# A change to a kernel

A Trainium2 kernel in raw Bass. Each change is traced through the code before it is run; then its result is given, and at the end why.

## The inputs

From the reference program:

~~~python
kernel_name = 'mk_seq_postln_d2_jaxref_r8_c44c4c'
~~~

The reference program's inputs, by name, type and shape:

~~~text
L0_attn_x: float32 [4, 512, 128]
L0_attn_Wq: float32 [128, 512]
L0_attn_Wkv: float32 [128, 1024]
L0_attn_Wout: float32 [512, 128]
L0_attn_lambda_q1: float32 [32]
L0_attn_lambda_k1: float32 [32]
L0_attn_lambda_q2: float32 [32]
L0_attn_lambda_k2: float32 [32]
L0_attn_gamma: float32 [64]
L0_ffn_input_patterns: float32 [1024, 128]
L0_ffn_process_input_weights: float32 [512, 1024]
L0_ffn_process_values: float32 [512, 64]
L0_ffn_output_input_weights: float32 [1024, 64]
L0_ffn_output_patterns: float32 [1024, 128]
L1_attn_W_in: float32 [128, 384]
L1_attn_b_in: float32 [384]
L1_attn_W_out: float32 [128, 128]
L1_attn_b_out: float32 [128]
L1_attn_gamma: float32 [128]
L1_attn_beta: float32 [128]
L1_ffn_router_w: float32 [8, 128]
L1_ffn_w_fc: float32 [8, 512, 128]
L1_ffn_w_proj: float32 [8, 128, 512]
L1_ffn_shared_fc: float32 [512, 128]
L1_ffn_shared_proj: float32 [128, 512]
~~~

## The kernel

This version passes the check below. Parts that the changes do not touch are left out, as marked.

~~~python
from contextlib import ExitStack
import math
import numpy as np
import concourse.bass as bass
from concourse import mybir
F32 = mybir.dt.float32
F16 = mybir.dt.float16
ALU = mybir.AluOpType
ACT = mybir.ActivationFunctionType
AX = mybir.AxisListType
P = 128
D = 128
B = 4
# ... lines 14 to 16 left out
TPB = S // P
# ... lines 18 to 22 left out
LAMBDA_INIT = 0.8 - 0.6 * math.exp(-0.3)
SROWS = 96
PRING = 16
N_IN, N_PROC, N_OUT, D_PV = 1024, 512, 1024, 64
K_IN, K_PROC, K_OUT = N_IN // 8, N_PROC // 8, N_OUT // 8
NE, FF = 8, 512
NX = NE + 1
# ... lines 30 to 32 left out
class Links:
    def __init__(self, eng, sem, base=0):
        self.eng, self.sem, self.base, self.n = eng, sem, base, 0
    def __call__(self, ins):
        self.n += 1
        ins.then_inc(self.sem, 1)
        self.eng.wait_ge(self.sem, self.base + self.n)
class AttnPlan:
    def __init__(self, layer):
# ... lines 42 to 45 left out
        self.scale = self.dh ** -0.5
# ... lines 47 to 65 left out
        assert self.UB % 2 == 0
# ... lines 67 to 89 left out
def attention(nc, M, plan):
    A, L, J, W = plan, plan.layer, plan.J, plan.W
    PS = M.PS
    ctx = ExitStack()
    def sem(name, layer=plan.layer):
        return ctx.enter_context(nc.semaphore(f"l{L}_{name}")) if layer == L else None
    with ctx:
# ... lines 97 to 113 left out
        own = sem("own")
        pool_own = sem("pool_own")
        carried = sem("carried")
# ... lines 117 to 133 left out
        def _(sp):
            def load_xb(b):
                if L == 0:
                    sp.dma_start(M.xb[:], M.xT_dram[:, bass.ds(b * S, S)]).then_inc(xb_in, 16)
                else:
                    sp.dma_start(M.xb[:], M.xT[:, bass.ds(b * S, S)]).then_inc(xb_in, 16)
            def wait(s, value):
                sp.wait_ge(s, value)
                if not isinstance(value, int):
                    sp.sem_inc(carried, 1)
# ... lines 144 to 163 left out
            if L == 0:
                M.load_weights(sp, weights_in)
                for par in range(2):
                    sp.sem_inc(sums_out[par], 1)
# ... lines 168 to 172 left out
            else:
# ... lines 174 to 180 left out
                for g in range(W):
                    sp.sem_inc(stack_in[g], 16 * A.nd)
            max_row(A.NP + A.per_window - 1, 0, 0)
            def batch(b, first, last):
# ... lines 185 to 191 left out
                for w in range(W):
# ... lines 193 to 200 left out
                    if L == 0 and not first and w == 1:
                        for par in range(2):
                            wait(sums_out[par], 1 + 16 * (W // 2 * b))
                        sp.dma_start(M.csum[:], M.sums_dram[bass.ds(b - 1, 1)].rearrange("o g j (a c) -> (o g j a) c", c=64))\
                          .then_inc(csum_in, 16)
                    if L == 0 and not first and w == 2:
                        wait(factors, b)
                        sp.dma_start(M.r_dram[bass.ds(b - 1, 1)].rearrange("o (p c) -> (o p) c", c=64), M.crec[:])\
# ... lines 209 to 211 left out
                        for half in range(2):
                            for j in range(2):
                                src = M.r_dram[bass.ds(b - 1, 1)].rearrange("o (h s j q) -> o j s h q", h=4, s=2, j=2)
                                sp.dma_start(M.rsum[half][64 * j:64 * j + 64], src[:, j, half].broadcast_to([64, 4, S]))\
# ... lines 216 to 230 left out
                    if L == 0:
                        wait(sums_evac, 1 + W * b + w + 1)
                        sp.dma_start(M.sums_dram[bass.ds(b, 1), w].rearrange("a t q -> (a t) q"),
                                     M.sums[w % 2][0:2 * 32:32, :]).then_inc(sums_out[w % 2], 16)
            batch(0, True, False)
            with sp.Fori(1, B - 1) as b:
# ... lines 237 to 242 left out
        def _(pool):
            def wait(s, value):
                pool.wait_ge(s, value)
                if not isinstance(value, int):
                    pool.sem_inc(pool_carried, 1)
            if L == 0:
# ... lines 249 to 251 left out
                pool.sem_inc(divided, 1)
                def batch(b, first, last):
# ... lines 254 to 256 left out
                    for w in range(W):
                        wait(pv_done, A.credit + steps + 4 * (w - 1))
                        wait(exp_done, J * (steps + 4 * w + 2))
                        for j in range(J):
                            a, c = ((4 * w + i) * J + j for i in range(2))
                            ins = nc.gpsimd.tensor_tensor(M.esum[w % 2][:, j, :], M.Pr[:, a % PRING, :],
                                                          M.Pr[:, c % PRING, :], ALU.add)
                        ins.then_inc(pool_own, 1)
# ... lines 265 to 267 left out
                        for j in range(J):
                            c = (4 * w + 2) * J + j
                            ins = nc.gpsimd.tensor_tensor(M.esum[w % 2][:, j, :], M.esum[w % 2][:, j, :],
                                                          M.Pr[:, c % PRING, :], ALU.add)
                        ins.then_inc(added, 1)
                        if first or w < 2:
                            continue
                        for i in (2 * (w - 2), 2 * (w - 2) + 1):
                            hp, kind = i // 3, i % 3
                            o = [M.o[:, half, hp, bass.ds((b - 1) * S, S)] for half in range(2)]
# ... lines 278 to 280 left out
                            if kind < 2:
                                ins = nc.gpsimd.tensor_tensor(o[kind], o[kind], M.rsum[kind][:, hp, :], ALU.mult)
                            else:
                                wait(divided, 1 + 12 * (b - 1) + i)
                                ins = nc.gpsimd.tensor_tensor(o[0], o[0], o[1], ALU.add)
                            ins.then_inc(divided, 1)
                batch(0, True, False)
                with pool.Fori(1, B - 1) as b:
                    batch(b, False, False)
                batch(B - 1, False, True)
            else:
                def turn_q(n):
                    raw = M.raw
                    wait(proj_out, 5 * n + 2)
                    nc.gpsimd.tensor_tensor(M.raw[:, 0, :], M.raw[:, 0, :], M.cos[:], ALU.mult)
                    nc.gpsimd.tensor_tensor(M.raw[:, 1, :], M.raw[:, 1, :], M.sin[:], ALU.mult).then_inc(pool_own, 1)
                    wait(pool_own, 3 * n + 1)
                    nc.gpsimd.tensor_tensor(M.raw[:, 0, :], M.raw[:, 0, :], M.raw[:, 1, :], ALU.add).then_inc(pool_own, 1)
# ... lines 299 to 303 left out
                    nc.gpsimd.tensor_tensor(M.qk[:, 0, 1, 0, :], M.raw[:, 0, :], M.qk[:, 0, 0, 0, :], ALU.subtract)\
                      .then_inc(q_split, 1)
                def take_v(n):
# ... lines 307 to 309 left out
                    nc.gpsimd.tensor_tensor(
# ... lines 311 to 313 left out
                        ALU.add).then_inc(v_next, 1)
# ... lines 315 to 319 left out
                wait(own, 3)
# ... lines 321 to 335 left out
                with pool.Fori(0, B - 1) as b:
                    batch(b, False, False)
                batch(B - 1, False, True)
                nc.gpsimd.tensor_tensor(M.x[:], M.x[:], M.x[:], ALU.add).then_inc(doubled, 1)
                wait(doubled, 1)
                nc.gpsimd.tensor_tensor(M.x[:], M.x[:], M.bo[:].rearrange("p (o d) -> p o d", o=1).broadcast_to([P, NT, D]),
                                        ALU.add)
        @block.tensor
        def _(pe):
            pe.sem_inc(pv_done, A.credit)
# ... lines 346 to 375 left out
            def project(i, nb):
                pe.wait_ge(xb_in, 16 * (nb + 1))
                if i == 0 and not (isinstance(nb, int) and nb == 0):
                    pe.wait_ge(o_evac, 1 + W * (nb - 1))
                if not (isinstance(nb, int) and nb == 0 and i == 0):
                    pe.wait_ge(proj_out, 5 * nb + i)
                if i < 4:
                    w_ = (M.WinR if i % 2 else M.Win)[:, (i // 2) * D:(i // 2 + 1) * D]
                    mm = pe.matmul(PS[:, 7, :], w_, M.xb[:], start=True, stop=True)
                else:
                    for c in range(4):
                        mm = pe.matmul(PS[:, 7, c * D:(c + 1) * D], M.xb[:, c * P:(c + 1) * P], M.Win[:, 2 * D:3 * D],
                                       start=True, stop=True)
                mm.then_inc(proj_ready, 1)
# ... lines 390 to 435 left out
            else:
                for i in range(5):
                    project(i, 0)
# ... lines 439 to 447 left out
            def batch(b, last):
                base = A.U0 + b * A.UB
                for k in range(4 * W):
# ... lines 451 to 470 left out
                    else:
                        for place in range(2):
# ... lines 473 to 479 left out
                            if not last and (w, s, place) in A.proj:
                                project(A.proj[(w, s, place)], b + 1)
                    if turn_due:
                        turn_max(base, turn, (w + 1) % 2, written)
            with pe.Fori(0, B - 1) as b:
# ... lines 485 to 487 left out
        def _(act):
            def exp(k, b, j):
# ... lines 490 to 493 left out
                nc.scalar.activation(M.Pr[:, n % PRING, :], PS[:, 4 + n % 2, :], ACT.Exp, scale=A.scale)\
# ... lines 495 to 501 left out
            def take_projection(i, nb):
# ... lines 503 to 510 left out
                if i < 4:
                    bias = M.bqk[:, (0, 2, 1, 3)[i]:(0, 2, 1, 3)[i] + 1]
                    nc.scalar.activation(M.raw[:, i, :], PS[:, 7, :], ACT.Identity, bias=bias).then_inc(proj_out, 1)
                else:
                    nc.scalar.activation(M.raw[:, i, :], PS[:, 7, :], ACT.Copy).then_inc(proj_out, 1)
            if L == 0:
                act.wait_ge(weights_in, 16 * M.n_l0)
                act.wait_ge(own, 2)
# ... lines 519 to 527 left out
            act.sem_inc(o_evac, 1)
            if L == 0:
                act.sem_inc(sums_evac, 1)
            def batch(b, last):
                base = A.U0 + b * A.UB
                for k in range(4 * W):
# ... lines 534 to 545 left out
                    if s == 3:
                        act.wait_ge(pv_done, A.credit + 4 * W * b + k + 1)
                        if L == 0:
                            nc.scalar.activation(M.o[:, w % 2, w // 2, bass.ds(b * S, S)], PS[:, 6, :], ACT.Copy)\
# ... lines 550 to 552 left out
                        else:
                            nc.scalar.activation(M.o[:, w, bass.ds(b * S, S)], PS[:, A.banks[w % 2], :], ACT.Copy)\
                              .then_inc(o_evac, 1)
            with act.Fori(0, B - 1) as b:
# ... lines 557 to 559 left out
        def _(dve):
# ... lines 561 to 571 left out
            def piece(base, local, name, hi_count):
# ... lines 573 to 577 left out
                else:
                    part = 0 if name[0] == "q" else 2
                    dve.wait_ge(hi_done, hi_count)
                    nc.vector.tensor_tensor(M.qk[:, int(name[1]), part + 1], PS[:, bank:bank + 2, :],
                                            M.qk[:, int(name[1]), part], ALU.subtract).then_inc(sm_free, 1)
            def turn_k(i, n, own0):
                raw = M.raw
                if i == 0:
                    dve.wait_ge(proj_out, 5 * n + 3)
                    nc.vector.tensor_tensor(raw[:, 2, :], raw[:, 2, :], M.cos[:], ALU.mult).then_inc(own, 1)
                elif i == 1:
                    dve.wait_ge(proj_out, 5 * n + 4)
                    nc.vector.tensor_tensor(raw[:, 3, :], raw[:, 3, :], M.sin[:], ALU.mult).then_inc(own, 1)
                elif i == 2:
                    dve.wait_ge(own, own0 + 2)
                    nc.vector.tensor_tensor(raw[:, 2, :], raw[:, 2, :], raw[:, 3, :], ALU.add).then_inc(own, 1)
                elif i == 3:
                    dve.wait_ge(own, own0 + 3)
                    if not (isinstance(n, int) and n == 0):
                        dve.wait_ge(bounce_out[0], 16 * n)
                    nc.vector.tensor_copy(M.qk[:, 0, 2, 0, :], raw[:, 2, :]).then_inc(own, 1)
                else:
                    dve.wait_ge(own, own0 + 4)
                    nc.vector.tensor_tensor(M.qk[:, 0, 3, 0, :], raw[:, 2, :], M.qk[:, 0, 2, 0, :], ALU.subtract)\
# ... lines 602 to 606 left out
            if L == 0:
                link = Links(dve, own)
                dve.wait_ge(weights_in, 16 * M.n_l0)
                link(nc.vector.tensor_tensor(M.lamp[:], M.lam[:].rearrange("p (a b) d -> p a b d", b=2)[:, :, 0, :],
                                             M.lam[:].rearrange("p (a b) d -> p a b d", b=2)[:, :, 1, :], ALU.mult))
                link(nc.vector.tensor_reduce(M.lams[:, 0:2], M.lamp[:], AX.X, ALU.add))
                dve.wait_ge(lam_e, 1)
                link(nc.vector.tensor_tensor(M.lams[:, 4:5], M.lams[:, 3:4], M.lams[:, 2:3], ALU.subtract))
                link(nc.vector.tensor_scalar(M.nlam[:], M.lams[:, 4:5], -LAMBDA_INIT, None, ALU.add))
                link(nc.vector.scalar_tensor_tensor(out=M.sign[:, 0:1], in0=M.sign[:, 2:3], scalar=M.nlam[:, 0:1],
                                                    in1=M.sign[:, 1:2], op0=ALU.mult, op1=ALU.add))
# ... lines 618 to 625 left out
            else:
                nc.vector.memset(M.Vn[:], 0.0).then_inc(own, 1)
                dve.wait_ge(own, 1)
                nc.vector.memset(M.Vn[:].rearrange("p k (h e) -> p k h e", e=32)[:, :, :, DH1], 1.0).then_inc(own, 1)
                dve.wait_ge(own, 2)
                nc.vector.tensor_copy(M.V[:], M.Vn[:]).then_inc(own, 1)
# ... lines 632 to 639 left out
            def batch(b, first, last):
                base = A.U0 + b * A.UB
                hi, ni = 0, 0
                for w in range(W):
                    for s in range(4):
# ... lines 645 to 655 left out
                        if s == 0 and w == 2 and not first:
                            dve.wait_ge(csum_in, 16 * b)
                            nc.vector.reciprocal(M.crec[:], M.csum[:]).then_inc(own, 1)
                            dve.wait_ge(own, 5 + b)
                            nc.vector.tensor_scalar(M.crec[:], M.crec[:], M.sign[:, 0:1], None, ALU.mult).then_inc(factors, 1)
# ... lines 661 to 674 left out
            with dve.Fori(1, B - 1) as b:
# ... lines 676 to 680 left out
def l0_output(nc, M):
    PS = M.PS
# ... lines 683 to 685 left out
    def sem(name):
        return ctx.enter_context(nc.semaphore(f"out0_{name}"))
    with ctx:
# ... lines 689 to 694 left out
        own = sem("own")
# ... lines 696 to 705 left out
        var = sem("var")
        std = sem("std")
# ... lines 708 to 714 left out
        def _(sp):
# ... lines 716 to 723 left out
            for half in range(2):
                for j in range(2):
                    src = M.r_dram[B - 1:B].rearrange("o (h s j q) -> o j s h q", h=4, s=2, j=2)
                    sp.dma_start(M.rsum[half][64 * j:64 * j + 64], src[:, j, half].broadcast_to([64, 4, S])).then_inc(r_in, 16)
# ... lines 728 to 731 left out
        def _(dve):
            link = Links(dve, own)
            dve.wait_ge(csum_in, 16)
            link(nc.vector.reciprocal(M.crec[:], M.csum[:]))
            nc.vector.tensor_scalar(M.crec[:], M.crec[:], M.sign[:, 0:1], None, ALU.mult).then_inc(factors, 1)
            dve.wait_ge(w_in, 16 * 4)
            for h in range(HP):
                ins = nc.vector.tensor_scalar(M.Wout[:, h, :], M.Wout[:, h, :], M.gam0[:, 0:1], 1.0 - LAMBDA_INIT,
                                              ALU.mult, ALU.mult)
            link(ins)
            def invert(b):
                dve.wait_ge(rms, b + 1)
                link(nc.vector.tensor_scalar(M.rmsb[b % 2], M.rmsb[b % 2], EPS_RMS, None, ALU.add))
                nc.vector.reciprocal(M.rmsb[b % 2], M.rmsb[b % 2]).then_inc(inv, 1)
            def norm(b):
                for h in range(HP):
                    o = M.o[:, 0, h, b * S:(b + 1) * S]
                    dve.wait_ge(spr, HP * b + h + 1)
                    nc.vector.tensor_tensor(o, o, PS[:, 2 + h % 2, :], ALU.mult).then_inc(normed, 1)
            def finish(b):
                x = M.x[:, TPB * b:TPB * (b + 1), :]
                dve.wait_ge(y, b + 1)
                link(nc.vector.tensor_tensor(x, x, PS[:, 5, :].rearrange("p (t d) -> p t d", d=D), ALU.add))
                layernorm(nc, dve, link, M, TPB * b, TPB, var, std, b + 1, done=x1)
# ... lines 756 to 758 left out
            nc.vector.tensor_tensor(o[:, 0], o[:, 0], M.rsum[0][:], ALU.mult)
            link(nc.vector.tensor_tensor(o[:, 1], o[:, 1], M.rsum[1][:], ALU.mult))
            nc.vector.tensor_tensor(o[:, 0], o[:, 0], o[:, 1], ALU.add).then_inc(diff, 1)
# ... lines 762 to 770 left out
        def _(act):
# ... lines 772 to 777 left out
            def root(b):
                act.wait_ge(ms, b + 1)
                if b >= 2:
                    act.wait_ge(spr, HP * (b - 1))
                nc.scalar.activation(M.rmsb[b % 2], PS[:, 4, :], ACT.Sqrt).then_inc(rms, 1)
            square(0)
            root(0)
            square(1)
            for b in range(B):
                if b + 1 < B:
                    root(b + 1)
# ... lines 789 to 792 left out
                act.wait_ge(var, b + 1)
                nc.scalar.activation(M.std[:, 0:TPB], M.mv[:, 0:TPB, 1], ACT.Sqrt, bias=M.eps[:, 0:1]).then_inc(std, 1)
# ... lines 795 to 804 left out
        def _(pe):
# ... lines 806 to 821 left out
            def project(b):
                pe.wait_ge(own, 2)
                if b >= 1:
                    pe.wait_ge(yT_c, b)
                for h in range(HP):
                    pe.wait_ge(normed, HP * b + h + 1)
                    mm = pe.matmul(PS[:, 6, :], M.Wout[:, h, :], M.o[:, 0, h, b * S:(b + 1) * S],
                                   start=(h == 0), stop=(h == HP - 1))
                mm.then_inc(yT, 1)
# ... lines 831 to 840 left out
            project(0)
            turn_y(0)
            for b in range(B):
# ... lines 844 to 853 left out
                if b + 1 < B:
                    project(b + 1)
# ... lines 856 to 866 left out
def layernorm(nc, dve, link, M, first, n, var, std, count, out=None, done=None):
# ... lines 868 to 870 left out
    for t in range(n):
        ins = nc.vector.bn_stats(M.stats[:, t, :], src(t))
    link(ins)
    for t in range(n):
        ins = nc.vector.bn_aggr(M.mv[:, t, :], M.stats[:, t, :])
    ins.then_inc(var, 1)
    dve.wait_ge(std, count)
    link(nc.vector.reciprocal(M.rstd[:, 0:n], M.std[:, 0:n]))
    for t in range(n):
        ins = nc.vector.tensor_scalar(out(t), src(t), M.mv[:, t, 0:1], M.rstd[:, t:t + 1], ALU.subtract, ALU.mult)
    if done is None:
        link(ins)
    else:
        ins.then_inc(done, 1)
def ffn(nc, M):
    PS = M.PS
    NTI, NTP, NTO = N_IN // P, N_PROC // P, N_OUT // P
    ctx = ExitStack()
    def sem(name):
        return ctx.enter_context(nc.semaphore(f"ffn_{name}"))
    with ctx:
        sT = sem("sT")
        own = sem("own")
# ... lines 894 to 905 left out
        var = sem("var")
        std = sem("std")
# ... lines 908 to 916 left out
        NC = 2 * NX
# ... lines 918 to 926 left out
        def _(pool):
            nc.gpsimd.memset(M.wscale[:], WSCALE).then_inc(w_sc, 1)
            pool.wait_ge(w_sc, 1)
            for c in range(NC):
# ... lines 931 to 933 left out
                nc.gpsimd.tensor_tensor(M.wtmp[:, c % 2, :], M.wst[:, c % M.NSTAGE, :],
                                        M.wscale[:].broadcast_to([P, 512]), ALU.mult).then_inc(w_sc, 1)
# ... lines 936 to 938 left out
                nc.gpsimd.tensor_tensor(lo, M.wtmp[:, c % 2, :], hi, ALU.subtract).then_inc(w_lo, 1)
            nc.gpsimd.memset(M.Ks[0:SROWS], 0.0)
        @block.tensor
        def _(pe):
# ... lines 943 to 966 left out
            for n in range(NTO):
                mm = pe.matmul(PS[0:B, 3, 0:D], M.colb[:, n * B:(n + 1) * B], M.opat[:, n, :],
# ... lines 969 to 971 left out
            for b in range(B):
                mm = pe.matmul(PS[:, 7, b * D:(b + 1) * D], M.sel[:, b * P:(b + 1) * P], M.res[:], start=True, stop=True)
# ... lines 974 to 982 left out
        def _(act):
# ... lines 984 to 986 left out
            for c in range(NC):
                act.wait_ge(w_in[c % M.NSTAGE], 16 * (c // M.NSTAGE + 1))
                nc.scalar.activation(M.wh[:, c, :], M.wst[:, c % M.NSTAGE, :], ACT.Copy, scale=WSCALE).then_inc(w_hi, 1)
# ... lines 990 to 993 left out
            nc.scalar.activation(M.rowb[:, 0:N_PROC], M.rowa[:, 0:N_PROC], ACT.Exp, bias=M.tops[:, 8:9]).then_inc(pexp, 1)
# ... lines 995 to 1001 left out
            nc.scalar.activation(M.res[:], PS[0:B, 3, 0:D], ACT.Copy).then_inc(res_c, 1)
            for i in range(2 * B):
                act.wait_ge(var, i + 1)
                nc.scalar.activation(M.std[:, 0:TPB], M.mv[:, 0:TPB, 1], ACT.Sqrt, bias=M.eps[:, 0:1]).then_inc(std, 1)
        @block.vector
        def _(dve):
            link = Links(dve, own)
# ... lines 1009 to 1017 left out
            link(nc.vector.tensor_scalar(M.rowa[:], PS[0:B, 4:6, :].rearrange("p a b -> p (a b)"), 1.0 / S, None, ALU.mult))
            link(nc.vector.tensor_copy(M.rowc[:], M.rowa[:]))
            take_top(N_IN, K_IN)
            nc.vector.scalar_tensor_tensor(out=M.rowb[:], in0=M.rowc[:], scalar=MSHIFT, in1=M.rowa[:],
                                           op0=ALU.is_equal, op1=ALU.mult).then_inc(rep, 1)
            dve.wait_ge(lin_g, 1)
            link(nc.vector.tensor_copy(M.rowc[:, 0:N_PROC], M.rowa[:, 0:N_PROC]))
            def negate_max():
                nc.vector.tensor_scalar(M.tops[:, 8:9], M.tops[:, 0:1], -1.0, None, ALU.mult).then_inc(pmax, 1)
            take_top(N_PROC, K_PROC, negate_max)
            dve.wait_ge(pexp, 1)
            link(nc.vector.scalar_tensor_tensor(out=M.rowb[:, 0:N_PROC], in0=M.rowc[:, 0:N_PROC], scalar=MSHIFT,
                                                in1=M.rowb[:, 0:N_PROC], op0=ALU.is_equal, op1=ALU.mult))
            link(nc.vector.tensor_reduce(M.tops[:, 9:10], M.rowb[:, 0:N_PROC], AX.X, ALU.add))
            link(nc.vector.reciprocal(M.tops[:, 10:11], M.tops[:, 9:10]))
            nc.vector.tensor_scalar(M.rowb[:, 0:N_PROC], M.rowb[:, 0:N_PROC], M.tops[:, 10:11], None,
                                    ALU.mult).then_inc(rep, 1)
# ... lines 1035 to 1037 left out
            nc.vector.scalar_tensor_tensor(out=M.rowb[:], in0=M.rowc[:], scalar=MSHIFT, in1=M.rowa[:],
                                           op0=ALU.is_equal, op1=ALU.mult).then_inc(rep, 1)
            dve.wait_ge(spreadb, 1)
            def take_xnT(b):
                dve.wait_ge(xnT, b + 1)
                nc.vector.tensor_scalar(M.xT[:, b * S:(b + 1) * S], PS[:, 4 + b % 2, :], M.gb1[:, 0:1], M.gb1[:, 1:2],
                                        ALU.mult, ALU.add).then_inc(xnT_c, 1)
            for b in range(B):
                x = M.x[:, TPB * b:TPB * (b + 1), :]
                row = PS[:, 7, b * D:(b + 1) * D].rearrange("p (o d) -> p o d", o=1).broadcast_to([P, TPB, D])
                link(nc.vector.tensor_tensor(x, x, row, ALU.add))
                layernorm(nc, dve, link, M, TPB * b, TPB, var, std, 2 * b + 1)
                if b >= 2:
                    dve.wait_ge(xnT, b - 1)
                layernorm(nc, dve, link, M, TPB * b, TPB, var, std, 2 * b + 2, out=lambda t: M.xn[b % 2][:, t, :], done=xn)
# ... lines 1053 to 1055 left out
def l1_output(nc, M):
    PS = M.PS
    ctx = ExitStack()
    def sem(name):
        return ctx.enter_context(nc.semaphore(f"out1_{name}"))
    with ctx:
# ... lines 1062 to 1067 left out
        own = sem("own")
        var = sem("var")
        std = sem("std")
# ... lines 1071 to 1080 left out
        def _(pe):
# ... lines 1082 to 1092 left out
            def project(t):
                pe.wait_ge(cxT_c, t + 1)
                if t >= 2:
                    pe.wait_ge(y_added, t - 1)
                pe.matmul(PS[:, 4 + t % 2, 0:D], M.cxT[t % 2][:], M.Wo1[:], start=True, stop=True).then_inc(y, 1)
# ... lines 1098 to 1109 left out
            for t in range(NT):
# ... lines 1111 to 1113 left out
                project(t)
# ... lines 1115 to 1118 left out
        def _(act):
# ... lines 1120 to 1123 left out
            for t in range(NT):
# ... lines 1125 to 1128 left out
                if t % TPB == TPB - 1:
                    act.wait_ge(var, t // TPB + 1)
                    nc.scalar.activation(M.std[:, 0:TPB], M.mv[:, 0:TPB, 1], ACT.Sqrt, bias=M.eps[:, 0:1]).then_inc(std, 1)
# ... lines 1132 to 1137 left out
        def _(dve):
            link = Links(dve, own)
            def take_lo(b):
                dve.wait_ge(x3T_h, b + 1)
                nc.vector.tensor_tensor(M.xTl[:, b * S:(b + 1) * S], PS[:, 6, :], M.xTh[:, b * S:(b + 1) * S],
                                        ALU.subtract).then_inc(lo, 1)
            for t in range(NT):
                dve.wait_ge(oT, t + 1)
                heads = PS[:, t % 2, :].rearrange("p (h e) -> p h e", e=32)
                link(nc.vector.reciprocal(M.rden[:], heads[:, :, DH1]))
                nc.vector.tensor_tensor(M.cx[t % 2][:].rearrange("p (h e) -> p h e", e=DH1), heads[:, :, 0:DH1],
                                        spread(M.rden[:], DH1), ALU.mult).then_inc(cx, 1)
                dve.wait_ge(y, t + 1)
                nc.vector.tensor_tensor(M.x[:, t, :], M.x[:, t, :], PS[:, 4 + t % 2, 0:D], ALU.add).then_inc(y_added, 1)
                if t % TPB == TPB - 1:
                    b = t // TPB
                    dve.wait_ge(y_added, t + 1)
                    layernorm(nc, dve, link, M, TPB * b, TPB, var, std, b + 1, done=x3)
# ... lines 1156 to 1158 left out
            dve.wait_ge(logit, B)
            lg = PS[:, 7, 0:NT * NE].rearrange("p (t e) -> p t e", e=NE)
            prob, one, two, three = M.rt[:, 0], M.rt1[:, 0], M.rt1[:, 1], M.rt1[:, 2]
            link(nc.vector.tensor_reduce(one, lg, AX.X, ALU.max))
            nc.vector.tensor_tensor(prob, lg, spread(one, NE), ALU.subtract).then_inc(lsub, 1)
            dve.wait_ge(lexp, 1)
            link(nc.vector.tensor_reduce(two, prob, AX.X, ALU.add))
            link(nc.vector.reciprocal(three, two))
            link(nc.vector.tensor_tensor(prob, prob, spread(three, NE), ALU.mult))
            other = prob.rearrange("p t (o e) -> p t o e", o=1).broadcast_to([P, NT, NE, NE])
            mine = prob.rearrange("p t (e o) -> p t e o", o=1).broadcast_to([P, NT, NE, NE])
            tri = M.tri[:].rearrange("p (o e j) -> p o e j", o=1, e=NE).broadcast_to([P, NT, NE, NE])
            nc.vector.tensor_tensor(M.gt[:], other, mine, ALU.is_gt)
            link(nc.vector.tensor_tensor(M.eq[:], other, mine, ALU.is_equal))
            link(nc.vector.tensor_tensor(M.eq[:], M.eq[:], tri, ALU.mult))
            link(nc.vector.tensor_tensor(M.gt[:], M.gt[:], M.eq[:], ALU.add))
            link(nc.vector.tensor_reduce(M.rt[:, 1], M.gt[:], AX.X, ALU.add))
            link(nc.vector.scalar_tensor_tensor(out=M.rt[:, 1], in0=M.rt[:, 1], scalar=1.5, in1=prob,
                                                op0=ALU.is_lt, op1=ALU.mult))
            link(nc.vector.tensor_reduce(one, M.rt[:, 1], AX.X, ALU.add))
            link(nc.vector.tensor_scalar(one, one, 1e-9, None, ALU.max))
            link(nc.vector.reciprocal(two, one))
            link(nc.vector.tensor_scalar(two, two, 1.0 / WSCALE, None, ALU.mult))
            link(nc.vector.memset(M.comb[:], 1.0 / WSCALE))
            link(nc.vector.tensor_tensor(M.comb[:, :, 0:NE], M.rt[:, 1], spread(two, NE), ALU.mult))
def moe(nc, M):
    PS = M.PS
    NF = FF // P
    U = NX * NF
    HB, OB = 3, 3
    ctx = ExitStack()
    def sem(name):
        return ctx.enter_context(nc.semaphore(f"moe_{name}"))
    with ctx:
        h_ready = sem("h_ready")
        h_free = sem("h_free")
        sq_done = sem("sq_done")
        hi_done = sem("hi_done")
        lo_done = sem("lo_done")
        p_done = sem("p_done")
        o_free = sem("o_free")
        own = sem("own")
        var = sem("var")
# ... lines 1202 to 1210 stand in the diff
            def hidden(u, g):
                e, f = u // NF, u % NF
                pe.wait_ge(h_free, U * g + u + 1)
                cols = slice(e * FF + f * P, e * FF + (f + 1) * P)
                xh, xl = M.xTh[:, bass.ds(g * S, S)], M.xTl[:, bass.ds(g * S, S)]
                out = PS[:, u % HB, :]
                pe.matmul(out, M.fch[:, cols], xh, start=True, stop=False)
                pe.matmul(out, M.fch[:, cols], xl, start=False, stop=False)
                pe.matmul(out, M.fcl[:, cols], xh, start=False, stop=True).then_inc(h_ready, 1)
            def project(u, g):
                e, f = u // NF, u % NF
                if f == 0:
                    pe.wait_ge(o_free, NX * g + e + 1)
                pe.wait_ge(lo_done, 2 + U * g + u + 1)
                hh, hl = M.hh[u % 2], M.hl[u % 2]
                for t in range(TPB):
                    out = PS[:, 4 + e % OB, t * D:(t + 1) * D]
                    cols = slice(t * P, (t + 1) * P)
                    w = (e * NF + f) * D
                    pe.matmul(out, hh[:, cols], M.prh[:, w:w + D], start=(f == 0 and t == 0), stop=False,
                              skip_group_check=True)
                    pe.matmul(out, hh[:, cols], M.prl[:, w:w + D], start=False, stop=False, skip_group_check=True)
# ... lines 1233 to 1265 stand in the diff
        @block.vector
# ... lines 1267 to 1316 stand in the diff
    M = Memory()
    M.out_dram = out
    with ExitStack() as ctx:
        def sb(name, shape, dt=F32):
            return ctx.enter_context(nc.sbuf_tensor(name, shape, dt))
        def dram(name, shape, dt=F32):
            return nc.dram_tensor(name, shape, dt, kind="Internal").ap()
        M.PS = ctx.enter_context(nc.psum_tensor("PS", [P, 8, BANK], F32))
        M.sums_dram = dram("sums_scratch", [B, 8, 2, S])
        M.r_dram = dram("r_scratch", [B, 16 * S])
        M.qk0_dram = dram("qk0_scratch", [2, 4, 2 * P, S], F16)
        M.qk_dram = dram("qk_scratch", [4, P, S], F16)
        M.x_dram, M.xT_dram = I["x"], I["xT"]
        M.gamma0_dram, M.Wout_dram, M.blk_dram, M.spread_dram = I["gamma0"], I["Wout"], I["blk"], I["spread"]
        M.x = sb("x_tokens", [P, NT, D])
        M.xT = sb("x_transposed", [P, T])
        M.ident = sb("ident", [P, P])
        M.eps = sb("eps", [P, 1])
        M.stats = sb("stats", [P, TPB, 6])
        M.mv = sb("mv", [P, TPB, 2])
        M.std = sb("std", [P, TPB])
        M.rstd = sb("rstd", [P, TPB])
        M.xb = sb("xb", [P, S])
        M.Qs = sb("q_stack", [SROWS + 1, NQK, S], F16)
        M.Ks = sb("k_stack", [SROWS + 1, NQK, S], F16)
        M.Pr = sb("exp_ring", [P, PRING, S])
        M.qk = sb("qk_parts", [P, 2, 4, 2, S], F16)
        M.V = sb("V", [P, 4, 512])
        M.Vn = sb("V_next", [P, 4, 512])
        M.negm = sb("neg_max", [P, 2, 16])
        M.mrow = [sb(f"max_row{i}", [16, P], F16) for i in range(2)]
        M.ones = sb("ones", [P, 32])
        M.actsum = sb("actsum", [P, N_IN // P, B])
        M.ffn_in = ctx.enter_context(nc.semaphore("ffn_in"))
        M.piwT = M.qk[:].rearrange("p h a b c -> p (h a b c)").bitcast(F32).rearrange("p (n c) -> p n c", c=N_PROC)
        with ExitStack() as l0:
            def sb0(name, shape, dt=F32):
                return l0.enter_context(nc.sbuf_tensor(name, shape, dt))
            M.o = sb0("o0", [P, 2, H0 // 2, T])
            M.Wq = sb0("Wq", [P, 512])
            M.Wkv = sb0("Wkv", [P, 1024])
            M.sums = [sb0(f"sums{i}", [P, S]) for i in range(2)]
            M.esum = [sb0(f"exp_sums{i}", [P, 2, S]) for i in range(2)]
# ... lines 1360 to 1364 left out
            def load_l0(sp, sem):
                pairs = [(M.Wq, I["Wq"]), (M.Wkv, I["Wkv"]), (M.ident, I["ident"]), (M.eps, I["eps"])]
# ... lines 1367 to 1369 left out
                sp.dma_start(M.sign[:, 1:3], I["half"]).then_inc(sem, 16)
            M.n_l0, M.load_weights = 6, load_l0
            attention(nc, M, AttnPlan(0))
            M.Wout = M.Wq[:].rearrange("p (h n) -> p h n", n=D)
# ... lines 1374 to 1379 left out
            vn, vv = (v[:].rearrange("p a b -> p (a b)") for v in (M.Vn, M.V))
            M.patT, M.oiwT = vn[:, 0:N_IN], vn[:, N_IN:2 * N_IN]
            M.opat = vv[:, 0:1024].rearrange("p (n d) -> p n d", d=D)
            M.pv = vv[:, 1024:1280].rearrange("p (n d) -> p n d", d=D_PV)
            M.sel, M.gb1 = vv[0:B, 1280:1280 + B * P], vv[:, 1792:1794]
# ... lines 1385 to 1394 left out
        with ExitStack() as l1:
            def sb1(name, shape, dt=F32):
                return l1.enter_context(nc.sbuf_tensor(name, shape, dt))
            M.wh, M.wl = sb1("w_high", [P, 2 * NX, FF], F16), sb1("w_low", [P, 2 * NX, FF], F16)
            M.Wo1 = sb1("Wo1", [P, D])
            M.rT = sb1("routerT", [P, NE])
            M.tri = sb1("tri", [P, NE * NE])
            M.comb = sb1("comb", [P, NT, NX])
            M.Win = sb1("Win", [P, 3 * D])
            M.WinR = sb1("WinR", [P, 2 * D])
            M.cos, M.sin = sb1("cos", [P, S]), sb1("sin", [P, S])
            M.bqk, M.bv, M.bo = sb1("bqk", [P, 4]), sb1("bv", [P, D]), sb1("bo", [P, D])
            with ExitStack() as fc:
# ... lines 1408 to 1413 left out
                M.res = sbf("res", [B, D])
                M.xn = [sbf(f"xn{i}", [P, TPB, D]) for i in range(2)]
# ... lines 1416 to 1418 left out
                def load_l1(sp, sem):
# ... lines 1420 to 1423 left out
                    for dst, src in [(M.bv, I["bv"]), (M.bo, I["bo"])]:
                        sp.dma_start(dst[:], src.broadcast_to([P, D])).then_inc(sem, 16)
                M.load_l1, M.n_l1 = load_l1, 10
                def load_chunk(sp, c):
                    e, dst = c % NX, M.wst[:, c % M.NSTAGE, :]
                    if c < NX:
                        return sp.dma_start(dst, I["fcT"][e] if e < NE else I["sfcT"])
                    w = I["prT"][e] if e < NE else I["sprT"]
                    return sp.dma_start(dst.rearrange("p (f d) -> p f d", d=D), w.rearrange("(f p) d -> p f d", p=P))
                M.load_chunk = load_chunk
                ffn(nc, M)
            if debug == "x2":
                return M
            with ExitStack() as l1a:
                def sba(name, shape, dt=F32):
                    return l1a.enter_context(nc.sbuf_tensor(name, shape, dt))
                M.o = sba("o1", [P, 4, T])
                with ExitStack() as at:
                    def sbt(name, shape, dt=F32):
                        return at.enter_context(nc.sbuf_tensor(name, shape, dt))
                    M.raw = sbt("raw", [P, 5, S])
                    attention(nc, M, AttnPlan(1))
                    if debug == "o1":
                        return M
                NW = NX * FF
                wh, wl = (w[:].rearrange("p c n -> p (c n)") for w in (M.wh, M.wl))
                M.fch, M.prh, M.fcl, M.prl = wh[:, 0:NW], wh[:, NW:2 * NW], wl[:, 0:NW], wl[:, NW:2 * NW]
                with ExitStack() as po:
                    def sbp(name, shape, dt=F32):
                        return po.enter_context(nc.sbuf_tensor(name, shape, dt))
                    M.rden = sbp("rden", [P, 16])
                    M.cx = [sbp(f"cx{i}", [P, D]) for i in range(2)]
                    M.cxT = [sbp(f"cxT{i}", [P, P]) for i in range(2)]
                    M.rt, M.rt1 = sbp("rt", [P, 2, NT, NE]), sbp("rt1", [P, 3, NT])
                    vv = M.V[:].rearrange("p a b -> p (a b)")
                    M.gt = vv[:, 0:1024].rearrange("p (t e j) -> p t e j", e=NE, j=NE)
                    M.eq = vv[:, 1024:2048].rearrange("p (t e j) -> p t e j", e=NE, j=NE)
                    qkf = M.qk[:].rearrange("p h a b c -> p (h a b c)")
                    M.xTh, M.xTl = qkf[:, 0:T], qkf[:, T:2 * T]
                    l1_output(nc, M)
                    of = M.o[:].rearrange("p g t -> p (g t)")
                    oh = of.bitcast(F16)
                    M.r = [of[:, i * S:(i + 1) * S] for i in range(2)]
                    M.sq = [of[:, (2 + i) * S:(3 + i) * S] for i in range(2)]
# ... lines 1468 to 1475 stand in the diff
    return M
def kernel(**inputs):
    import concourse.bacc as bacc
    from concourse.bass_utils import run_bass_kernel_spmd
    def row(name):
        return np.asarray(inputs[name])
    def laid(a):
        return np.ascontiguousarray(a)
    x = row("L0_attn_x").reshape(T, D)
    Win = row("L1_attn_W_in")
    within = np.arange(DH1)
    within[:RD] = within[:RD].reshape(-1, 2)[:, ::-1].reshape(-1)
    swap = (np.arange(D).reshape(-1, DH1)[:, within]).reshape(-1)
    b_in = row("L1_attn_b_in")
    t = np.arange(S, dtype=np.float32)
    inv_freq = (np.float32(1.0) / np.power(np.float32(10000.0), np.arange(0, RD, 2, dtype=np.float32) / np.float32(RD)))
    freqs = np.repeat(t[:, None] * inv_freq[None, :].astype(np.float32), 2, axis=-1)
    cos = np.ones((DH1, S), np.float32)
    sin = np.zeros((DH1, S), np.float32)
    cos[:RD] = np.cos(freqs).T
    sin[:RD] = np.sin(freqs).T * np.where(np.arange(RD) % 2 == 0, -1.0, 1.0)[:, None]
    blk = np.zeros((P, 32), np.float32)
    blk[:DV0, 0] = 1.0 / DV0
    blk[DV0:, 1] = 1.0 / DV0
    sel = np.zeros((B, B * P), np.float32)
    for b in range(B):
        sel[b, b * P:(b + 1) * P] = 1.0
    half = np.stack([1.0 - np.arange(P) // 16 % 2, np.arange(P) // 16 % 2], axis=1).astype(np.float32)
    spread_rows = np.zeros((P, 4, 2, DV0), np.float32)
    for h in range(4):
        for j in range(2):
            spread_rows[32 * h + j, h, j] = 1.0
    spread_rows = spread_rows.reshape(P, 4 * P)
    def by_half(w):
        return laid(w.reshape(D, 4, 2, 2, DH0).transpose(0, 1, 3, 2, 4).reshape(D, 512))
    arrays = {
        "x": laid(x), "xT": laid(x.T),
        "Wq": by_half(row("L0_attn_Wq")),
        "Wkv": laid(np.concatenate([by_half(row("L0_attn_Wkv")[:, :512]), row("L0_attn_Wkv")[:, 512:]], axis=1)),
        "half": half, "spread": spread_rows,
         "Wout": row("L0_attn_Wout"),
        "lam": laid(np.stack([row(f"L0_attn_lambda_{n}") for n in ("q1", "k1", "q2", "k2")])),
        "gamma0": laid(np.tile(row("L0_attn_gamma"), 2)[:, None]),
# ... lines 1519 to 1521 left out
        "Win": Win, "WinR": laid(np.concatenate([Win[:, :D][:, swap], Win[:, D:2 * D][:, swap]], axis=1)),
        "bqk": laid(np.stack([b_in[:D], b_in[D:2 * D], b_in[:D][swap], b_in[D:2 * D][swap]], axis=1)),
        "bv": laid(b_in[None, 2 * D:]), "bo": laid(row("L1_attn_b_out")[None]),
# ... lines 1525 to 1529 left out
        "ident": np.eye(P, dtype=np.float32), "eps": np.full((P, 1), EPS_LN, np.float32), "blk": blk, "sel": sel,
        "cos": laid(np.tile(cos, (D // DH1, 1))), "sin": laid(np.tile(sin, (D // DH1, 1))),
# ... lines 1532 to 1539 left out
    out = nc.dram_tensor("out_0", (B, S, D), F32, kind="ExternalOutput").ap()
# ... lines 1541 to 1543 left out
~~~

## The check

Each version is built for the chip and then run in the instruction-level simulator with its race detector on. The run must end, and the outputs must be finite and agree with the reference within bounds. A version can fail by a data race, a semaphore race, a deadlock, NaN or inf, wrong values, a read of memory that it has not written, or a refusal by the build. The simulator fills memory that was never written with NaN and refuses most reads of bytes that still belong to an earlier tile.

## Change 1, to the kernel above

~~~diff
--- before.py
+++ after.py
@@ -1202,9 +1202,8 @@
         std = sem("std")
         carried = sem("carried")
         y_ready = sem("y_ready")
-        y_out = sem("y_out")
+        y_out = [sem(f"y_out{i}") for i in range(2)]
         block = ctx.enter_context(nc.Block())
-        NL = 1 + 1 + 1
         @block.tensor
         def _(pe):
             pe.sem_inc(p_done, 2)
@@ -1233,33 +1232,38 @@
                     mm = pe.matmul(out, hl[:, cols], M.prh[:, w:w + D], start=False, stop=(f == NF - 1 and t == TPB - 1),
                                    skip_group_check=True)
                 mm.then_inc(p_done, 1)
-            with pe.Fori(0, B) as g:
-                hidden(0, g)
-                hidden(1, g)
-                for u in range(U):
-                    if u + 2 < U:
-                        hidden(u + 2, g)
-                    project(u, g)
+            with pe.Fori(0, B // 2) as i:
+                hidden(0, 2 * i)
+                hidden(1, 2 * i)
+                for n in range(2 * U):
+                    if n + 2 < 2 * U:
+                        hidden((n + 2) % U, 2 * i + (n + 2) // U)
+                    project(n % U, 2 * i + n // U)
         @block.scalar
         def _(act):
             act.sem_inc(h_free, HB)
-            with act.Fori(0, B) as g:
-                for u in range(U):
+            def root(g):
+                act.wait_ge(var, g + 1)
+                nc.scalar.activation(M.std[:, 0:TPB], M.mv[:, 0:TPB, 1], ACT.Sqrt, bias=M.eps[:, 0:1]).then_inc(std, 1)
+            with act.Fori(0, B // 2) as i:
+                for k in range(2 * U):
+                    g, u = 2 * i + k // U, k % U
                     n = U * g + u
+                    if k == U + 4:
+                        root(g - 1)
                     act.wait_ge(h_ready, n + 1)
                     act.wait_ge(sq_done, n + 1)
                     nc.scalar.activation(M.r[u % 2][:], PS[:, u % HB, :], ACT.Relu, scale=1.0 / WSCALE).then_inc(h_free, 1)
                     act.wait_ge(h_free, HB + n + 1)
                     act.wait_ge(p_done, n + 1)
                     nc.scalar.activation(M.hh[u % 2][:], M.r[u % 2][:], ACT.Square).then_inc(hi_done, 1)
-                act.wait_ge(var, g + 1)
-                nc.scalar.activation(M.std[:, 0:TPB], M.mv[:, 0:TPB, 1], ACT.Sqrt, bias=M.eps[:, 0:1]).then_inc(std, 1)
+                root(2 * i + 1)
         @block.gpsimd
         def _(pool):
             pool.sem_inc(sq_done, 2)
-            with pool.Fori(0, B) as g:
-                for u in range(U):
-                    n = U * g + u
+            with pool.Fori(0, B // 2) as i:
+                for u in range(2 * U):
+                    n = 2 * U * i + u
                     pool.wait_ge(h_free, HB + n + 1)
                     pool.wait_ge(lo_done, n + 1)
                     nc.gpsimd.tensor_tensor(M.sq[u % 2][:], M.r[u % 2][:], M.r[u % 2][:], ALU.mult).then_inc(sq_done, 1)
@@ -1267,50 +1271,72 @@
         def _(dve):
             dve.sem_inc(lo_done, 2)
             dve.sem_inc(o_free, OB)
-            def combine(e, g):
+            def combine(e, g, half):
                 dve.wait_ge(p_done, 2 + U * g + NF * (e + 1))
                 dve.wait_ge(o_free, OB + NX * g + e)
                 for t in range(TPB):
-                    prev = M.xg[:, t, :] if e == 0 else M.acc[:, t, :]
-                    ins = nc.vector.scalar_tensor_tensor(out=M.acc[:, t, :], in0=PS[:, 4 + e % OB, t * D:(t + 1) * D],
-                                                         scalar=M.cg[:, t, e:e + 1], in1=prev, op0=ALU.mult, op1=ALU.add)
+                    prev = (M.xg if e == 0 else M.acc)[half][:, t, :]
+                    ins = nc.vector.scalar_tensor_tensor(out=M.acc[half][:, t, :], in0=PS[:, 4 + e % OB, t * D:(t + 1) * D],
+                                                         scalar=M.cg[half][:, t, e:e + 1], in1=prev, op0=ALU.mult, op1=ALU.add)
                 ins.then_inc(o_free, 1)
-            with dve.Fori(0, B) as g:
-                link = Links(dve, own, g * NL)
-                nc.vector.tensor_copy(M.cg[:], M.comb[:, bass.ds(TPB * g, TPB), :])
-                link(nc.vector.tensor_copy(M.xg[:], M.x[:, bass.ds(TPB * g, TPB), :]))
-                for u in range(U):
+            def statistics(g, half):
+                dve.wait_ge(o_free, OB + NX * (g + 1))
+                if not half:
+                    dve.wait_ge(y_ready, 1 + g)
+                for t in range(TPB):
+                    ins = nc.vector.bn_stats(M.stats[:, t, :], M.acc[half][:, t, :])
+                ins.then_inc(own, 1)
+                dve.wait_ge(own, 3 * (g - half) + 3 + 2 * half)
+                dve.sem_inc(carried, 1)
+                for t in range(TPB):
+                    ins = nc.vector.bn_aggr(M.mv[:, t, :], M.stats[:, t, :])
+                ins.then_inc(var, 1)
+            def scale(g, half):
+                dve.wait_ge(std, g + 1)
+                nc.vector.reciprocal(M.rstd[:, 0:TPB], M.std[:, 0:TPB]).then_inc(own, 1)
+                dve.wait_ge(own, 3 * (g - half) + 4 + 2 * half)
+                dve.wait_ge(y_out[half], 1 + 8 * (g - half))
+                for t in range(TPB):
+                    ins = nc.vector.tensor_scalar(M.y[half][:, t, :], M.acc[half][:, t, :], M.mv[:, t, 0:1],
+                                                  M.rstd[:, t:t + 1], ALU.subtract, ALU.mult)
+                ins.then_inc(y_ready, 1)
+            dve.sem_inc(y_ready, 1)
+            with dve.Fori(0, B // 2) as i:
+                for k in range(2 * U):
+                    half, u = k // U, k % U
+                    g = 2 * i + half
+                    if u == 0:
+                        nc.vector.tensor_copy(M.cg[half], M.comb[:, bass.ds(TPB * g, TPB), :])
+                        nc.vector.tensor_copy(M.xg[half], M.x[:, bass.ds(TPB * g, TPB), :]).then_inc(own, 1)
+                        dve.wait_ge(own, 3 * (g - half) + 1 + half)
                     n = U * g + u
                     dve.wait_ge(sq_done, 2 + n + 1)
                     dve.wait_ge(hi_done, n + 1)
                     dve.wait_ge(p_done, n + 1)
                     nc.vector.tensor_tensor(M.hl[u % 2][:], M.sq[u % 2][:], M.hh[u % 2][:], ALU.subtract).then_inc(lo_done, 1)
                     if u % NF == 1 and u > NF:
-                        combine(u // NF - 1, g)
-                combine(NX - 1, g)
-                dve.wait_ge(o_free, OB + NX * (g + 1))
-                for t in range(TPB):
-                    ins = nc.vector.bn_stats(M.stats[:, t, :], M.acc[:, t, :])
-                link(ins)
-                dve.sem_inc(carried, 1)
-                for t in range(TPB):
-                    ins = nc.vector.bn_aggr(M.mv[:, t, :], M.stats[:, t, :])
-                ins.then_inc(var, 1)
-                dve.wait_ge(std, g + 1)
-                link(nc.vector.reciprocal(M.rstd[:, 0:TPB], M.std[:, 0:TPB]))
-                dve.wait_ge(y_out, 1 + 16 * g)
-                for t in range(TPB):
-                    ins = nc.vector.tensor_scalar(M.y[:, t, :], M.acc[:, t, :], M.mv[:, t, 0:1], M.rstd[:, t:t + 1],
-                                                  ALU.subtract, ALU.mult)
-                ins.then_inc(y_ready, 1)
-                assert link.n == NL
+                        combine(u // NF - 1, g, half)
+                    if k == U + 1:
+                        combine(NX - 1, g - 1, 0)
+                    if k == U + 3:
+                        statistics(g - 1, 0)
+                    if k == U + 7:
+                        scale(g - 1, 0)
+                combine(NX - 1, 2 * i + 1, 1)
+                statistics(2 * i + 1, 1)
+                scale(2 * i + 1, 1)
         @block.sync
         def _(sp):
-            sp.sem_inc(y_out, 1)
-            with sp.Fori(0, B) as g:
-                sp.wait_ge(y_ready, g + 1)
-                sp.dma_start(M.out_dram[bass.ds(g, 1)].rearrange("b (t p) d -> p (b t) d", p=P), M.y[:]).then_inc(y_out, 16)
-            sp.wait_ge(y_out, 1 + 16 * B)
+            for half in range(2):
+                sp.sem_inc(y_out[half], 1)
+            with sp.Fori(0, B // 2) as i:
+                for half in range(2):
+                    g = 2 * i + half
+                    sp.wait_ge(y_ready, 1 + g + 1)
+                    sp.dma_start(M.out_dram[bass.ds(g, 1)].rearrange("b (t p) d -> p (b t) d", p=P), M.y[half])\
+                      .then_inc(y_out[half], 16)
+            for half in range(2):
+                sp.wait_ge(y_out[half], 1 + 16 * (B // 2))
 class Memory:
     pass
 def build(nc, I, out, debug=None):
@@ -1468,8 +1494,10 @@
                     M.hh = [oh[:, (8 + i) * S:(9 + i) * S] for i in range(2)]
                     M.hl = [oh[:, (10 + i) * S:(11 + i) * S] for i in range(2)]
                     vn = M.Vn[:].rearrange("p a b -> p (a b)")
-                    M.acc, M.xg, M.y = (vn[:, 512 * i:512 * (i + 1)].rearrange("p (t d) -> p t d", d=D) for i in range(3))
-                    M.cg = vn[:, 1536:1536 + TPB * NX].rearrange("p (t e) -> p t e", e=NX)
+                    halves = [vn, vv]
+                    M.acc, M.xg, M.y = ([v[:, 512 * i:512 * (i + 1)].rearrange("p (t d) -> p t d", d=D) for v in halves]
+                                        for i in range(3))
+                    M.cg = [v[:, 1536:1536 + TPB * NX].rearrange("p (t e) -> p t e", e=NX) for v in halves]
                     if debug == "x3":
                         return M
                     moe(nc, M)
~~~

### Trace

1. Hunks in diff order.
 - Semaphores: `y_out` becomes a pair. `NL` goes.
 - PE: the loop runs `B // 2` trips over `2 * U` units, and `hidden` runs two units ahead across the group boundary. PSUM banks 0-2 and 4-6 are touched.
 - Scalar: a `root` helper runs at `k == U + 4` and at the trip end. It touches `mv`, `std`, and the semaphores `var` and `std`.
 - Pool: same body with `n = 2 * U * i + u`.
 - Vector: `combine` takes `half`. `statistics` and `scale` for the even group move into the odd group's units. `own` is counted by hand, and `y_ready` starts at 1.
 - Sync: two stores per trip, one semaphore each.
 - Memory: `acc`, `xg`, `y` and `cg` become pairs, in `Vn` and in `V`.

2. Sizes. NF = 512/128 = 4 and U = 9*4 = 36. `xg` takes 512 columns as (t d) with D = 128, so TPB = 4. A half uses columns 0-1535 plus 1536 to 1571 for `cg`, inside the 2048 of `V` and of `Vn`. No allocation grows. 36 is divisible by 3 and by 2, and NX = 9 is divisible by OB = 3, so `u % HB`, `u % 2` and `e % OB` continue across groups.

3. Is `V` free during `moe`? `M.gt` and `M.eq` are views of `vv`, last used in `l1_output` to fill `M.rt`, and `comb` comes from `M.rt`. `gb1`, `sel` and `opat` also lie in `V`, but their printed readers are in `ffn`. `moe` reads `fch`, `prh`, `xTh`, `comb`, `x` and `o` views, and none of them is in `V`. First use of half 1: `tensor_copy` writes `cg[1]` and `xg[1]` at k = 36. `combine(0, g, 1)` writes `acc[1]` from `xg[1]` at k = 41, and `scale` writes `y[1]` before the DMA. No byte is read before it is written.

4. PE bounds. `hidden((n + 2) % U, 2 * i + (n + 2) // U)`: n = 33 gives (35, 2i). n = 34 gives (0, 2i+1). n = 69 gives (35, 2i+1), and n = 70 is skipped. The last group is 3, with columns 1536 to 2047 of T. Can early hidden(0, 2i+1) overwrite a bank still being read? It waits `h_free` >= 36g+1. With 3 preset, that means 36g-2 Relus are done, so unit 36g-3, the last user of bank 0, has been read. The wait of hidden(1, 2i+1), one count higher, covers bank 1.

5. PE output banks. `project` with f = 0 waits `o_free` >= 9g+e+1, so global expert 9g+e-3 is combined. For expert 2 of the odd group that is expert 8 of the even group, combined on Vector at k = 37. That combine waits `p_done` >= 2+36*(2i)+36, met by project(35, 2i), which PE issues before expert 2's unit 8. No cycle there.

6. Does `combine` at k = 37 carry the right arguments? There g = 2i+1, so `combine(NX - 1, g - 1, 0)` uses acc[0], cg[0], bank 4+8%3 = 6, and waits `o_free` >= 3+18i+8, met by its eight predecessors. At u = 1 the ordinary branch needs u > 4, so nothing doubles. At k = 41 combine(0, g, 1) waits for 3+9g, the count after expert 8. The order of increments is kept.

7. `own` on Vector, trip i = 0: copy half 0 gives 1 and waits 1. Copy half 1 gives 2 and waits 2. statistics(0,0) gives 3 and waits 3. scale(0,0) gives 4 and waits 4. statistics(1,1) gives 5 and waits 3*0+3+2 = 5. scale(1,1) gives 6 and waits 6. Trip 1 adds 6 to each, and `3 * (g - half)` with g - half = 2 adds 6 too. At the calls with `g - 1` and half 0 the base is 3*2i, as needed.

8. Can the Scalar wait in `root` deadlock? Before unit k = 40 it waits `var` >= 2i+1. Vector produces that at k = 39, needing `hi_done` of unit 39, which Scalar has already issued, and `sq_done`, which Pool derives from the Relu of unit 39. Vector also waits `y_ready` >= 1+2i: 1 in trip 0 from the `sem_inc`, 3 in trip 1 from two scales. Vector's k = 40 subtraction needs `hi_done` after `root`, and `root` does not need it. `scale` at k = 43 waits `std` >= 2i+1, from `root`. At the trip end, statistics(2i+1, 1) precedes Scalar's final `root`, then `scale`. No circle.

9. Is `mv` or `stats` overwritten early? Half 1's `statistics` lacks the `y_ready` wait. Its `bn_aggr` overwrites `mv`, read by Scalar's root(2i) and by Vector's scale at k = 43. The Scalar read finished before `std` reached 2i+1, which `scale` waited for. As for the Vector read, the combines after k = 43 increment `o_free`, and `statistics` waits `o_free` >= 3+9(2i+2), reached only by instructions later in the same Vector queue. The Trainium skill's VectorE page gives a strict FIFO queue and lets the next op start only after the pipe empties; its hazard is read-after-write, while this pair is a write after a read. `stats`: the old `bn_aggr` precedes `var`, which `root` and `std` passed through. Covered.

10. New read-after-write pairs on Vector: copies to combine are covered by the `own` wait. Combine to `bn_stats` is covered by `o_free` >= 3+9(g+1), the full count. `bn_stats` to `bn_aggr` and reciprocal to `tensor_scalar` both wait on `own`. `mv` in `scale` was written before `var`, hence before `std`. Even at k = 43, units 40-42 and combine(0, g, 1) touch neither `mv` nor `acc[0]`.

11. `std` and `rstd`: root(2i+1) writes `std` after `var` >= 2i+2, issued after Vector waited for reciprocal(2i) through `own`. `rstd` is rewritten only at the next `scale`, after many waited combines.

12. Reuse between trips: copy to cg[0] and xg[0] in trip 1 follows their last combines, known complete through the `o_free` waits. acc[0] is rewritten at k = 5 of trip 1, long after its scale at k = 43; acc[1] is rewritten at k = 41 of trip 1, after the scale that ended trip 0 and, before it, the `y_ready` >= 3 wait at k = 39.

13. Stores. Sync waits `y_ready` >= g+2: with 1 preset, g = 0 needs one scale and g = 3 needs four. `scale` waits `y_out[half]` >= 1+8(g-half) = 1+16i, so the earlier store of that half has fully landed; the skill's DMA page counts only the full 16 as landed. Two stores can be in flight, but on different semaphores, so no increments mix. The final wait is 1+32 = 33 on each, met.

14. Pool: `n = 2 * U * i + u` is the global unit, and parity by `u % 2` stays right. `hh`, `hl`, `sq` and `r` are guarded by `p_done`, `lo_done` and `sq_done` at n+1, all global counts, so the joined group boundary keeps the distance of two.

15. Legality: the DVE reads one PSUM input in `combine`, and Pool touches SBUF only. The generator unpack yields three lists of two. Expressions such as `(2*i+1)*S` are affine like the existing `(b - 1) * S`.

16. Weighing. No fault was found. The riskiest access is half 1's `bn_aggr` writing `mv` without `y_ready`. It is closed by `dve.wait_ge(o_free, OB + NX * (g + 1))` behind later Vector increments, with the `std` wait for Scalar. The remaining doubt is how the race detector treats same-engine order. The forecast is a pass.

Verdict before the run: it passes the check (chance of passing: 88 in 100).

### Result

The version passed the check.

## Why change 1 passed

A near version deadlocked:

~~~text
DeadlockException: Deadlock detected!
simulate(): machine quiescent with 31 timeline(s) still parked — deadlock:
  core 0 I-10606: parked on SemWait { wait: SyncWait { sync_type: semaphore, id: 239, ant_name: Some("moe_own"), wait_mode: sem_ge_reg, wait_value: None, wait_reg: Some("DVE_tmp_10060") }, receive_overhead_ns: 11 }
  core 0 I-10611: parked on SemWait { wait: SyncWait { sync_type: semaphore, id: 243, ant_name: Some("moe_y_ready"), wait_mode: sem_ge_reg, wait_value: None, wait_reg: Some("SP_tmp_10437") }, receive_overhead_ns: 0 }
[cut]
~~~

From that version to this one:

~~~diff
--- before.py
+++ after.py
@@ -1287,5 +1287,5 @@
                     ins = nc.vector.bn_stats(M.stats[:, t, :], M.acc[half][:, t, :])
                 ins.then_inc(own, 1)
-                dve.wait_ge(own, 3 * g + 2)
+                dve.wait_ge(own, 3 * (g - half) + 3 + 2 * half)
                 dve.sem_inc(carried, 1)
                 for t in range(TPB):
@@ -1295,5 +1295,5 @@
                 dve.wait_ge(std, g + 1)
                 nc.vector.reciprocal(M.rstd[:, 0:TPB], M.std[:, 0:TPB]).then_inc(own, 1)
-                dve.wait_ge(own, 3 * g + 3)
+                dve.wait_ge(own, 3 * (g - half) + 4 + 2 * half)
                 dve.wait_ge(y_out[half], 1 + 8 * (g - half))
                 for t in range(TPB):
@@ -1309,5 +1309,5 @@
                         nc.vector.tensor_copy(M.cg[half], M.comb[:, bass.ds(TPB * g, TPB), :])
                         nc.vector.tensor_copy(M.xg[half], M.x[:, bass.ds(TPB * g, TPB), :]).then_inc(own, 1)
-                        dve.wait_ge(own, 3 * g + 1)
+                        dve.wait_ge(own, 3 * (g - half) + 1 + half)
                     n = U * g + u
                     dve.wait_ge(sq_done, 2 + n + 1)
~~~

The easiest place to break was the hand count on `own`. The change drops `Links`, and it moves `statistics(g - 1, 0)` and `scale(g - 1, 0)` behind the odd group's copies. Vector's increments in a trip then run: copy 0, copy 1, statistics 0, scale 0, statistics 1, scale 1. With a trip base of `3 * (g - half)`, the waits that each cover the latest increment are 1, 2, 3, 4, 5, 6. The passing lines give `1 + half`, `3 + 2 * half` and `4 + 2 * half`, which are exactly those values.

The near version counted in group order. Its copy wait `3 * g + 1` asks for 4 at g = 1, when `own` has reached only 2. The increments that would raise it stand later in the same Vector stream, so nothing can meet the wait. The message shows a `moe_own` wait with a DVE register, and the sync engine's `moe_y_ready` wait starved behind it. It does not print the value, but the copy wait at g = 1 is the first on Vector's stream that cannot be met, so Vector stops there.

The near version's other two waits err the other way for half 0. `3 * g + 2` gives 2 where 3 is needed, and `3 * g + 3` gives 3 where 4 is needed, so they would pass before the awaited instruction finished (not run as a separate fault). For half 1 they give 5 and 6, which are right.

The deciding rule comes from the code: each wait on `own`, which Vector alone increments, must not exceed the increments issued so far, and it must equal them where it alone is to cover the latest instruction.

The trace in hindsight. The forecast was right. Step 7 decided it, walking `own` through 1 to 6 in program order. Step 9 is false in one phrase: "lets the next op start only after the pipe empties". The Trainium skill's VectorE page adds that a next op which is not held starts earlier. Step 9 also credits the wrong page: the strict FIFO queue of the Vector engine is stated on the TensorE and PSUM pages, not on the VectorE page. The overwrite of `mv` is still closed by that step's other line, the full `o_free` count incremented by later Vector instructions. The result shows only that this race detector reported no same-engine pair in this kernel; it does not settle the doubt in step 16 about same-engine order, and says nothing about the chip. The ownership of `V` in step 3 rests partly on left-out lines.

To carry over. When software pipelining moves one group's tail into the next group's body, recount each shared semaphore in the new issue order: where the waiting engine alone increments the semaphore, a wait above the count hangs, and a wait below it no longer covers the latest instruction.
